# A change to a kernel

A Trainium2 kernel in Tile for eight cores. Each change is traced through the code before it is run; then its result is given, and at the end why.

## The inputs

From the reference program:

~~~python
kernel_name = 'mk_adj_preln_d4_adj_r2_9d6167'
~~~

The reference program's inputs, by name, type and shape, before any split over the cores:

~~~text
x: bfloat16 [4096, 128]
adj: bfloat16 [4096, 4096]
L0_gnn_t: bfloat16 [1]
L0_gnn_alpha: bfloat16 [1]
L0_gnn_W: bfloat16 [128, 128]
L0_gnn_b: bfloat16 [128]
L1_gnn_ff0_w: bfloat16 [2, 128, 128]
L1_gnn_ff1_w: bfloat16 [2, 128, 128]
L1_gnn_attn_w: bfloat16 [2, 256]
L1_gnn_g1: bfloat16 [128]
L1_gnn_b1: bfloat16 [128]
L1_gnn_g2: bfloat16 [128]
L1_gnn_b2: bfloat16 [128]
L2_gnn_cmt_weight: bfloat16 [4096]
L2_gnn_W: bfloat16 [128, 128]
L2_gnn_a: bfloat16 [256]
~~~

## The kernel

This version passes the check below.

~~~python
import math
from concourse import mybir
import concourse.bass as bass
BF = mybir.dt.bfloat16
F32 = mybir.dt.float32
ALU = mybir.AluOpType
ACT = mybir.ActivationFunctionType
GROUPS = [list(range(8))]
PW = 134
NA = 4
CLAMP = 25.0
NEG = 9007199254740992.0
SYNC = mybir.DependencyInfo(mybir.DependencyClass.Sync, mybir.DependencyReason.DATA)
def input_shard_spec():
    return {"x": (("core_a", "core_b", "hbm"), None)}
def kernel(tc, ins, outs):
    nc = tc.nc
    V, S, G, T = nc.vector, nc.scalar, nc.gpsimd, nc.tensor
    adj, x = ins["adj"], ins["x"]
    fpool = tc.sbuf_pool(name="fl", bufs=1)
    with fpool as fp:
        flag = fp.tile([1, 1], mybir.dt.int32, name="flag")
        network(tc, ins, outs, False, flag)
        unsafe = nc.values_load_multi_w_load_instructions(flag[0:1, 0:1], min_val=0, max_val=1)[1][0]
        with tc.If(unsafe > 0):
            network(tc, ins, outs, True, flag)
def network(tc, ins, outs, safe, flag):
    nc = tc.nc
    V, S, G, T = nc.vector, nc.scalar, nc.gpsimd, nc.tensor
    adj, x = ins["adj"], ins["x"]
    with tc.sbuf_pool(name="sb", bufs=1) as sb, tc.sbuf_pool(name="wk", bufs=2) as wk, \
            tc.psum_pool(name="pacc", bufs=1) as pacc, tc.psum_pool(name="pm", bufs=4) as pm:
        def bank(dt=F32, n=512):
            return pm.tile([128, n], dt, name="bank")
        def acc4():
            return [pacc.tile([128, 512], F32, name=f"acc{i}") for i in range(4)]
        S.preload_act_table_set("natural_log_exp_and_others")
        x_own = sb.tile([128, 4, 128], BF, name="x_own")
        nc.scalar.dma_start(out=x_own[:], in_=x[:, :].rearrange("(p q) f -> p q f", q=4))
        w0 = sb.tile([128, 128], BF, name="w0")
        nc.scalar.dma_start(out=w0[:], in_=ins["L0_gnn_W"][:, :])
        al = sb.tile([128, 1], BF, name="al")
        nc.sync.dma_start(out=al[:], in_=ins["L0_gnn_alpha"][:].unsqueeze(0).broadcast_to((128, 1)))
        bb = sb.tile([128, 128], BF, name="bb")
        nc.scalar.dma_start(out=bb[:], in_=ins["L0_gnn_b"][:].unsqueeze(0).broadcast_to((128, 128)))
        pid = nc.sync.partition_id()
        vpid = nc.vector.partition_id()
        arow = adj[bass.ds(pid * 512, 512), :].rearrange("(p q) c -> p q c", q=4)
        ccol = adj[:, bass.ds(pid * 512, 512)].rearrange("(r p q) c -> r p q c", r=8, q=4)
        A, a_dma = [], []
        for c in range(8):
            t = sb.tile([128, 4, 512], BF, name=f"A{c}", tag=f"A{c}")
            a_dma.append(nc.sync.dma_start(out=t[:], in_=arow[:, :, c * 512:(c + 1) * 512]))
            A.append(t)
        ident = sb.tile([128, 128], BF, name="ident")
        V.memset(ident[:], 0.0)
        G.affine_select(out=ident[:], in_=ident[:], pattern=[[-1, 128]], compare_op=ALU.not_equal, fill=1.0, base=0, channel_multiplier=1)
        cst = sb.tile([128, 5], F32, name="cst")
        V.memset(cst[:, 0:1], 1e-5)
        V.memset(cst[:, 1:2], 1e-10)
        V.memset(cst[:, 2:3], -1.0)
        V.memset(cst[:, 3:4], 4e-5)
        V.memset(cst[:, 4:5], -1.0 - math.log(2.0))
        eps, eps2, m1, eps4, melu = (cst[:, i:i + 1] for i in range(5))
        bad = sb.tile([128, 31], F32, name="bad")
        one_row = sb.tile([1, 128], BF, name="one_row")
        G.memset(one_row[:], 1.0)
        tiny_row = sb.tile([1, 129], BF, name="tiny_row")
        G.memset(tiny_row[:], 0.0)
        G.memset(tiny_row[:, 128:129], 1e-30)
        if safe:
            ident32 = sb.tile([128, 128], F32, name="ident32")
            V.tensor_copy(ident32[:], ident[:])
        def load_small(ap, shape, name):
            t = sb.tile(shape, BF, name=name)
            nc.gpsimd.dma_start(out=t[:], in_=ap)
            return t
        ff0 = load_small(ins["L1_gnn_ff0_w"][:, :, :].rearrange("k o f -> o k f"), [128, 2, 128], "ff0")
        ff1 = load_small(ins["L1_gnn_ff1_w"][:, :, :].rearrange("k o f -> o k f"), [128, 2, 128], "ff1")
        w2 = load_small(ins["L2_gnn_W"][:, :], [128, 128], "w2")
        aw = sb.tile([128, 2, 2], BF, name="aw")
        a2 = sb.tile([128, 2], BF, name="a2")
        gb = sb.tile([128, 4], BF, name="gb")
        with nc.allow_non_contiguous_dma(reason="tiny vectors"):
            nc.gpsimd.dma_start(out=aw[:], in_=ins["L1_gnn_attn_w"][:, :].rearrange("k (s c) -> c k s", s=2))
            nc.gpsimd.dma_start(out=a2[:], in_=ins["L2_gnn_a"][:].rearrange("(s c) -> c s", s=2))
            for i, n in enumerate(["g1", "b1", "g2", "b2"]):
                nc.gpsimd.dma_start(out=gb[:, i:i + 1], in_=ins["L1_gnn_" + n][:].unsqueeze(1))
        def bc(t):
            return t.unsqueeze(2).broadcast_to((128, 4, 128))
        def stats(src, mv, q):
            st = wk.tile([128, 6], F32, name="st", bufs=4)
            V.bn_stats(st[:], src)
            V.bn_aggr(mv[:, q, :], st[:])
        def add_mean(out, a, b, sign):
            t = wk.tile([128, 2], F32, name="rowsum", bufs=4)
            V.scalar_tensor_tensor(out=out, in0=a, scalar=1.0, in1=b, op0=ALU.mult, op1=ALU.add, accum_out=t[:, 0:1])
            V.tensor_scalar(out=t[:, 1:2], in0=t[:, 0:1], scalar1=sign / 128, scalar2=None, op0=ALU.mult)
            return t[:, 1:2]
        def exchange(evs, emit):
            with tc.collective(replica_groups=GROUPS, shared_outs=[e[:] for e in evs], sems=len(evs)) as cc:
                incs = [cc.remote_dma_broadcast_einops(e[:], emit(i), remote_sem=cc.sems[i], repeat="R p f -> S p R f") for i, e in enumerate(evs)]
                for i, e in enumerate(evs):
                    cc.wait_inc(cc.sems[i], incs[i], acquire=[e[:]])
        def evset(name, w=PW, n=4):
            return [sb.tile([128, 8, w], BF, name=f"{name}{i}", tag=f"ev{w}_{i}", bufs=2 if w == PW else 1) for i in range(n)]
        def rsqrt(mvv, name, bias, scale=1.0):
            sd = wk.tile([128, 4], F32, name="sd")
            S.activation(out=sd[:], in_=mvv, func=ACT.Ln, bias=bias, scale=scale)
            rs = sb.tile([128, 4], F32, name=name)
            S.activation(out=rs[:], in_=sd[:], func=ACT.Exp, scale=-0.5)
            return rs
        p = bank(BF, 128)
        T.transpose(p[:], w0[:], ident[:])
        w0T = sb.tile([128, 128], BF, name="w0T")
        S.copy(w0T[:], p[:])
        al2 = sb.tile([128, 2], F32, name="al2")
        V.tensor_copy(al2[:, 0:1], al[:])
        V.tensor_scalar(out=al2[:, 1:2], in0=al2[:, 0:1], scalar1=-1.0, scalar2=1.0, op0=ALU.mult, op1=ALU.add)
        ab = sb.tile([128, 2, 128], F32, name="ab")
        V.tensor_scalar(out=ab[:, 0, :], in0=bb[:], scalar1=al2[:, 0:1], scalar2=None, op0=ALU.mult)
        al1e = sb.tile([128, 1], F32, name="al1e")
        V.tensor_scalar(out=al1e[:], in0=al2[:, 1:2], scalar1=1e-30, scalar2=None, op0=ALU.add)
        V.tensor_scalar(out=ab[:, 1, :], in0=bb[:], scalar1=al1e[:], scalar2=None, op0=ALU.mult)
        mv0 = sb.tile([128, 4, 2], F32, name="mv0")
        g0 = sb.tile([128, 4, 128], BF, name="g0")
        for q in range(4):
            stats(x_own[:, q, :], mv0, q)
            V.tensor_scalar(out=g0[:, q, :], in0=x_own[:, q, :], scalar1=mv0[:, q, 0:1], scalar2=0.0, op0=ALU.subtract, op1=ALU.max)
        rs0 = rsqrt(mv0[:, :, 1], "rs0", eps)
        ra = sb.tile([128, 2, 4], F32, name="ra")
        V.tensor_scalar(out=ra[:, 0, :], in0=rs0[:], scalar1=al2[:, 0:1], scalar2=None, op0=ALU.mult)
        V.tensor_scalar(out=ra[:, 1, :], in0=rs0[:], scalar1=al2[:, 1:2], scalar2=None, op0=ALU.mult)
        pay0 = sb.tile([128, 4, PW], BF, name="pay0")
        own0 = sb.tile([128, 4, PW], BF, name="own0")
        V.tensor_copy(pay0[:, :, 128:129], al2[:, 0:1].unsqueeze(1).broadcast_to((128, 4, 1)))
        V.tensor_copy(own0[:, :, 128:129], al1e[:].unsqueeze(1).broadcast_to((128, 4, 1)))
        V.memset(pay0[:, :, 129:PW], 0.0)
        ev0 = evset("ev0")
        pt = bank(BF, 512)
        pv0 = bank()
        for q in range(4):
            T.transpose(pt[:, q * 128:(q + 1) * 128], g0[:, q, :], ident[:])
        gT0 = sb.tile([128, 512], BF, name="gT0")
        V.tensor_copy(gT0[:, 0:256], pt[:, 0:256])
        S.copy(gT0[:, 256:512], pt[:, 256:512])
        for q in range(4):
            T.matmul(pv0[:, q * 128:(q + 1) * 128], gT0[:, q * 128:(q + 1) * 128], w0T[:], start=True, stop=True)
        def emit0(q):
            last = V.scalar_tensor_tensor(out=pay0[:, q, 0:128], in0=pv0[:, q * 128:(q + 1) * 128], scalar=ra[:, 0, q:q + 1], in1=ab[:, 0, :], op0=ALU.mult, op1=ALU.add)
            if q == 3:
                for c in range(NA, 8):
                    tc.add_manual_dep(a_dma[c].ins, last.ins.name, SYNC, reason="broadcast first")
            return pay0[:, q, :]
        exchange(ev0, emit0)
        for q in range(4):
            V.scalar_tensor_tensor(out=own0[:, q, 0:128], in0=pv0[:, q * 128:(q + 1) * 128], scalar=ra[:, 1, q:q + 1], in1=ab[:, 1, :], op0=ALU.mult, op1=ALU.add)
        adjT = sb.tile([128, 32, 512], BF, name="adjT", tag="adjT")[:]
        maskP = sb.tile([128, 33, 512], BF, name="maskP")
        maskT = maskP[:, 0:32, :]
        Av = [t[:].rearrange("i q (p s) -> i q s p", s=4) for t in A]
        o0 = acc4()
        def l0_mm(r, s, q):
            T.matmul(o0[q][:, 0:129], adjT[:, s * 8 + r, q * 128:(q + 1) * 128], ev0[s][:, r, 0:129], start=False, stop=r == 7 and s == 3)
        def l0_tr(r):
            for h in range(2):
                pb = bank(BF, 1024)
                for j in range(2):
                    for q in range(4):
                        T.transpose(pb[:, j * 512 + q * 128:j * 512 + (q + 1) * 128], Av[r][:, q, 2 * h + j, :], ident[:])
                dst = adjT.rearrange("p (s r) i -> p r s i", r=8)[:, r, 2 * h:2 * h + 2, :]
                if (2 * r + h) % 5 in (1, 3):
                    S.copy(dst, pb[:].rearrange("p (s i) -> p s i", s=2))
                else:
                    V.tensor_copy(dst, pb[:].rearrange("p (s i) -> p s i", s=2))
        def l0_mask(r):
            by_r = [t.rearrange("p (s r) i -> p r s i", r=8)[:, r] for t in (maskT, adjT)]
            V.tensor_scalar(out=by_r[0], in0=by_r[1], scalar1=0.0, scalar2=None, op0=ALU.is_gt)
        order = tc.manual_schedule(engines={mybir.EngineType.PE, mybir.EngineType.DVE, mybir.EngineType.Activation})
        order.__enter__()
        for r in range(4):
            l0_tr(r)
        l0_mask(0)
        for q in range(4):
            T.matmul(o0[q][:, 0:129], ident[:], own0[:, q, 0:129], start=True, stop=False)
        def tr(in_, name):
            p = bank(BF, 128)
            T.transpose(p[:], in_, ident[:])
            t = sb.tile([128, 128], BF, name=name)
            S.copy(t[:], p[:])
            return t
        g32 = sb.tile([128, 4], F32, name="g32")
        V.tensor_copy(g32[:], gb[:])
        Lg = sb.tile([128, 128], BF, name="Lg")
        Lc = sb.tile([128, 128], BF, name="Lc")
        tmpw = wk.tile([128, 128], F32, name="tmpw", bufs=1)
        V.tensor_sub(tmpw[:], ident[:], ident[:, 127:128].broadcast_to((128, 128)))
        V.tensor_scalar(out=Lg[:], in0=tmpw[:], scalar1=g32[:, 0:1], scalar2=None, op0=ALU.mult)
        V.tensor_copy(Lg[:, 127:128], gb[:, 1:2])
        V.tensor_scalar(out=tmpw[:], in0=ident[:], scalar1=-1.0 / 128, scalar2=None, op0=ALU.add)
        V.tensor_scalar(out=Lc[:], in0=tmpw[:], scalar1=g32[:, 0:1], scalar2=None, op0=ALU.mult)
        C2 = sb.tile([128, 128], BF, name="C2")
        V.tensor_copy(C2[:], tmpw[:])
        b1rep = sb.tile([128, 128], BF, name="b1rep")
        V.tensor_copy(b1rep[:], gb[:, 1:2].broadcast_to((128, 128)))
        b2rep = sb.tile([128, 128], BF, name="b2rep")
        V.tensor_copy(b2rep[:], gb[:, 3:4].broadcast_to((128, 128)))
        Wp, ff1c, br1 = [], [], []
        wc = sb.tile([128, 4], BF, name="wc")
        gbias = sb.tile([128, 2], F32, name="gbias")
        gsum = sb.tile([128, 2], F32, name="gsum")
        def weights_k(k):
            R = sb.tile([128, 130], BF, name=f"R{k}")
            yield
            p = bank(BF, 128)
            T.transpose(p[:], ff0[:, k, :], ident[:])
            S.copy(R[:, 0:128], p[:])
            yield
            p = bank(F32, 2)
            T.matmul(p[:], ff0[:, k, :], aw[:, k, :], start=True, stop=True)
            V.tensor_copy(R[:, 128:130], p[:])
            yield
            p = bank(F32, 128)
            T.matmul(p[:], Lg[:], R[:, 0:128], start=True, stop=True)
            W = sb.tile([128, 129], BF, name=f"Wp{k}")
            S.copy(W[:, 0:128], p[:])
            V.tensor_copy(W[:, 128:129], ident[:, 127:128])
            Wp.append(W)
            yield
            p = bank(F32, 4)
            T.matmul(p[:, 0:2], Lc[:], R[:, 128:130], start=True, stop=True)
            V.tensor_copy(wc[:, k:4:2], p[:, 1::-1] if False else p[:, 0:2])
            yield
            p = bank(F32, 4)
            T.matmul(p[:, 0:2], b1rep[:], R[:, 128:130], start=True, stop=True)
            cs2 = wk.tile([128, 2], F32, name="cs2")
            V.tensor_copy(cs2[:], p[:, 0:2])
            V.tensor_tensor(out=gsum[:, k:k + 1], in0=cs2[:, 0:1], in1=cs2[:, 1:2], op=ALU.add)
            yield
            fT = tr(ff1[:, k, :], f"ff1T{k}")
            yield
            fg = wk.tile([128, 128], BF, name="fg")
            V.tensor_scalar(out=fg[:], in0=fT[:], scalar1=g32[:, 2:3], scalar2=None, op0=ALU.mult)
            yield
            p = bank(F32, 128)
            T.matmul(p[:], C2[:], fg[:], start=True, stop=True)
            fc = sb.tile([128, 129], BF, name=f"ff1c{k}")
            S.copy(fc[:, 0:128], p[:])
            G.memset(fc[:, 128:129], 1.0 / 128)
            ff1c.append(fc)
            yield
            p = bank(F32, 128)
            T.matmul(p[:], b2rep[:], fT[:], start=True, stop=True)
            br = sb.tile([128, 128], F32, name=f"br{k}")
            V.tensor_scalar(out=br[:], in0=p[:], scalar1=1.0, scalar2=0.5, op0=ALU.add, op1=ALU.mult)
            br1.append(br)
        W2 = sb.tile([128, 130], BF, name="W2")
        def weights_post():
            V.tensor_scalar(out=gbias[:], in0=gsum[:], scalar1=CLAMP, scalar2=-CLAMP, op0=ALU.min, op1=ALU.max)
            V.tensor_tensor(out=bad[:, 0:2], in0=gsum[:], in1=gbias[:], op=ALU.not_equal)
            V.tensor_scalar(out=gbias[:], in0=gbias[:], scalar1=0.99, scalar2=None, op0=ALU.mult)
            yield
            w2T = tr(w2[:], "w2T")
            yield
            V.tensor_copy(W2[:, 0:128], w2[:])
            yield
            p = bank(F32, 2)
            T.matmul(p[:], w2T[:], a2[:], start=True, stop=True)
            V.tensor_copy(W2[:, 128:130], p[:])
        wk0, wk1, wpost = weights_k(0), weights_k(1), weights_post()
        def wstep():
            next(wk0, None)
            next(wk1, None)
        for s in range(4):
            for r in range(4):
                for q in range(4):
                    l0_mm(r, s, q)
            if s == 3:
                l0_tr(4)
            wstep()
            l0_mask(s + 1) if s < 3 else None
        for r in range(4, 6):
            l0_tr(r + 1)
            wstep()
            for q in range(4):
                for s in range(4):
                    l0_mm(r, s, q)
            l0_mask(r)
            wstep()
        l0_tr(7)
        wstep()
        l0_mask(6)
        l0_mask(7)
        msave = sb.tile([128, 4, 128], BF, name="msave")
        mown = maskP[:].rearrange("p a b -> p (a b)").rearrange("p (s x) -> p s x", s=4)[:, :, bass.ds(vpid * 512, 128)]
        V.tensor_copy(msave[:], mown)
        V.tensor_tensor(out=mown, in0=msave[:], in1=ident[:].unsqueeze(1).broadcast_to((128, 4, 128)), op=ALU.max)
        for _ in wk0:
            pass
        for _ in wk1:
            pass
        for _ in wpost:
            pass
        for q in range(4):
            for r in (6, 7):
                for s in range(4):
                    l0_mm(r, s, q)
        order.__exit__(None, None, None)
        C = []
        for r in range(8):
            t = sb.tile([128, 4, 512], BF, name=f"C{r}", tag=f"A{r}")
            nc.sync.dma_start(out=t[:], in_=ccol[r])
            C.append(t)
        dinv = sb.tile([128, 4], F32, name="dinv")
        x1 = sb.tile([128, 4, 128], F32, name="x1")
        mv1 = sb.tile([128, 4, 2], F32, name="mv1")
        g1 = sb.tile([128, 4, 128], BF, name="g1")
        gT1 = sb.tile([128, 512], BF, name="gT1")
        pt = bank(BF, 512)
        pd = bank(F32, 16)
        pdv = pd[:].rearrange("p (q n) -> p q n", n=4)
        sg = sb.tile([128, 2, 4], F32, name="sg")
        mg = sb.tile([128, 4], F32, name="mg")
        order = tc.manual_schedule(engines={mybir.EngineType.DVE, mybir.EngineType.Activation})
        order.__enter__()
        def x1_relu(q):
            V.reciprocal(dinv[:, q:q + 1], o0[q][:, 128:129])
            t2 = wk.tile([128, 128], F32, name="t2", bufs=4)
            S.activation(out=t2[:], in_=o0[q][:, 0:128], func=ACT.Relu, scale=dinv[:, q:q + 1])
            return t2
        t2 = x1_relu(0)
        for q in range(4):
            sl = slice(q * 128, (q + 1) * 128)
            m = add_mean(x1[:, q, :], t2[:], x_own[:, q, :], -1.0)
            if q < 3:
                t2 = x1_relu(q + 1)
            stats(x1[:, q, :], mv1, q)
            S.activation(out=g1[:, q, :], in_=x1[:, q, :], func=ACT.Relu, bias=m, accum_out=sg[:, 0, q:q + 1])
            T.transpose(pt[:, sl], g1[:, q, :], ident[:])
            junk = wk.tile([128, 128], BF, name="junk")
            V.scalar_tensor_tensor(out=junk[:], in0=g1[:, q, :], scalar=1.0, in1=g1[:, q, :], op0=ALU.mult, op1=ALU.mult, accum_out=sg[:, 1, q:q + 1])
            S.copy(gT1[:, sl], pt[:, sl])
            T.matmul(pd[:, 4 * q:4 * q + 4], gT1[:, sl], wc[:], start=True, stop=True)
        V.tensor_scalar(out=mg[:], in0=sg[:, 0, :], scalar1=1.0 / 128, scalar2=None, op0=ALU.mult)
        wv = wk.tile([128, 4], F32, name="wv")
        mg2 = wk.tile([128, 4], F32, name="mg2")
        V.scalar_tensor_tensor(out=mg2[:], in0=sg[:, 0, :], scalar=-1.0 / 16384, in1=sg[:, 0, :], op0=ALU.mult, op1=ALU.mult)
        V.scalar_tensor_tensor(out=mg2[:], in0=mv1[:, :, 1], scalar=1e-5, in1=mg2[:], op0=ALU.mult, op1=ALU.add)
        V.scalar_tensor_tensor(out=wv[:], in0=sg[:, 1, :], scalar=1.0 / 128, in1=mg2[:], op0=ALU.mult, op1=ALU.add)
        order.__exit__(None, None, None)
        r2 = rsqrt(wv[:], "r2", eps2)
        ds = sb.tile([128, 4, 4], F32, name="ds")
        V.tensor_tensor(out=ds[:], in0=pdv[:, :, 0:4], in1=r2[:].unsqueeze(2).broadcast_to((128, 4, 4)), op=ALU.mult)
        dsc = sb.tile([128, 4, 4], F32, name="dsc")
        V.tensor_scalar(out=dsc[:], in0=ds[:], scalar1=CLAMP, scalar2=-CLAMP, op0=ALU.min, op1=ALU.max)
        pay1 = sb.tile([128, 2, 4, PW], BF, name="pay1")
        dv = ds[:, :, 2:4].rearrange("p q k -> p k q").unsqueeze(3)
        Fp = sb.tile([128, 4, 2], F32, name="Fp")
        S.activation(out=Fp[:], in_=dsc[:, :, 2:4], func=ACT.Exp, scale=0.01)
        rF = sb.tile([128, 4, 2], F32, name="rF")
        V.tensor_tensor(out=rF[:], in0=Fp[:], in1=r2[:].unsqueeze(2).broadcast_to((128, 4, 2)), op=ALU.mult)
        G.memset(pay1[:, :, :, 128:133], 0.0)
        G.tensor_copy(pay1[:, :, :, 129:130], dv)
        G.tensor_tensor(out=pay1[:, :, :, 130:131], in0=dv, in1=pay1[:, :, :, 129:130], op=ALU.subtract)
        S.activation(out=pay1[:, :, :, 133:134], in_=dsc[:, :, 2:4].rearrange("p q k -> p k q").unsqueeze(3), func=ACT.Exp, scale=0.99)
        S.activation(out=pay1[:, :, :, 127:128], in_=Fp[:].rearrange("p q k -> p k q").unsqueeze(3), func=ACT.Copy)
        ev1 = [evset("ev1a"), evset("ev1b")]
        Gc = sb.tile([128, 2, 4], BF, name="Gc")
        for k in range(2):
            S.activation(out=Gc[:, k, :], in_=dsc[:, :, k], func=ACT.Exp, scale=0.99, bias=gbias[:, k:k + 1])
        def emit1(i):
            k, q = i // 4, i % 4
            V.tensor_scalar(out=pay1[:, k, q, 0:127], in0=g1[:, q, 0:127], scalar1=mg[:, q:q + 1], scalar2=rF[:, q, k:k + 1], op0=ALU.subtract, op1=ALU.mult)
            return pay1[:, k, q, :]
        exchange(ev1[0] + ev1[1], emit1)
        V.tensor_tensor(out=bad[:, 2:18], in0=ds[:].rearrange("p q n -> p (q n)"), in1=dsc[:].rearrange("p q n -> p (q n)"), op=ALU.not_equal)
        Gk = []
        for k in range(2):
            ps = bank()
            for q in range(4):
                T.matmul(ps[:, q * 128:(q + 1) * 128], Gc[:, k, q:q + 1].broadcast_to((128, 128)), ident[:], start=True, stop=True)
            g = sb.tile([128, 512], BF, name=f"G{k}")
            S.copy(g[:], ps[:])
            Gk.append(g)
        rs1 = rsqrt(mv1[:, :, 1], "rs1", eps)
        h1 = sb.tile([128, 4, 128], BF, name="h1")
        x1m = sb.tile([128, 4, 128], F32, name="x1m")
        for q in range(4):
            G.tensor_scalar(out=h1[:, q, :], in0=g1[:, q, :], scalar1=rs1[:, q:q + 1], scalar2=1.0, op0=ALU.mult, op1=ALU.mult)
        G.tensor_scalar(out=x1m[:], in0=x1[:], scalar1=1.0, scalar2=-1.0, op0=ALU.mult, op1=ALU.add)
        RELU, RELUP, POOL, DVE = "relu", "relu+pool", "pool", "dve"
        KINDS1 = [RELUP, RELU, DVE, RELUP, DVE, RELUP, DVE, DVE]
        ORDER1 = [1, 2, 0, 4, 3, 6, 7, 5]
        KINDS2 = [RELU, POOL, DVE, RELU, POOL, RELU, DVE, DVE]
        ORDER2 = [0, 2, 3, 1, 5, 6, 7, 4]
        if not safe:
            TPa = sb.tile([128, 32, 512], BF, name="TPa", tag="adjT")
            TPb = sb.tile([128, 16, 512], BF, name="TPb")
            slots = [TPa[:, 4 * i:4 * i + 4, :] for i in range(8)] + [TPb[:, 4 * i:4 * i + 4, :] for i in range(4)]
        used = [0]
        def group_mask(i):
            return maskT[:, i * 4:i * 4 + 4, :]
        def head_slots(H, kinds):
            out = {}
            for i in range(8):
                out[i] = slots[used[0] % 12]
                used[0] += 1
            for i in range(8):
                if kinds[i] == RELU:
                    V.tensor_tensor(out=out[i], in0=H[:].unsqueeze(1).broadcast_to((128, 4, 512)), in1=group_mask(i), op=ALU.mult)
            return out
        def produce(H, ev, sl, kinds):
            for i in range(8):
                s, h = i // 2, i % 2
                for j in range(4):
                    c = ev[s][:, 4 * h + j, 132:134].bitcast(F32)
                    if kinds[i] in (RELU, RELUP):
                        S.activation(out=sl[i][:, j, :], in_=sl[i][:, j, :] if kinds[i] == RELU else H[:], func=ACT.Relu, scale=c, bias=m1)
                    else:
                        V.tensor_scalar(out=sl[i][:, j, :], in0=H[:], scalar1=c, scalar2=1.0, op0=ALU.mult, op1=ALU.max)
                if kinds[i] != RELU:
                    (V if kinds[i] == DVE else G).tensor_tensor(out=sl[i], in0=sl[i], in1=group_mask(i), op=ALU.mult)
        def safe_tiles(s_col, gsum_col, ev, alpha):
            def rows(col, name):
                hl = wk.tile([128, 2, 4], BF, name="hl")
                V.tensor_copy(hl[:, 0, :], col)
                V.tensor_tensor(out=hl[:, 1, :], in0=col, in1=hl[:, 0, :], op=ALU.subtract)
                pr = bank()
                for q in range(4):
                    for h in range(2):
                        T.matmul(pr[:, q * 128:(q + 1) * 128], hl[:, h, q:q + 1].broadcast_to((128, 128)), ident[:], start=h == 0, stop=h == 1)
                out = wk.tile([128, 512], F32, name=name, bufs=1)
                V.tensor_copy(out[:], pr[:])
                return out
            sf = wk.tile([128, 4], F32, name="sf")
            if gsum_col is None:
                V.tensor_copy(sf[:], s_col)
            else:
                V.tensor_scalar(out=sf[:], in0=s_col, scalar1=gsum_col, scalar2=None, op0=ALU.add)
            srow = rows(sf[:], "srow")
            dd = wk.tile([128, 2, 32], F32, name="dd")
            for s in range(4):
                V.tensor_tensor(out=dd[:, 0, s * 8:s * 8 + 8], in0=ev[s][:, :, 129], in1=ev[s][:, :, 130], op=ALU.add)
            V.tensor_scalar(out=dd[:, 1, :], in0=dd[:, 0, :], scalar1=CLAMP, scalar2=-CLAMP, op0=ALU.min, op1=ALU.max)
            V.tensor_scalar(out=dd[:, 1, :], in0=dd[:, 1, :], scalar1=-alpha, scalar2=None, op0=ALU.mult)
            def logits(t):
                e = wk.tile([128, 512], F32, name="sf_e")
                V.tensor_scalar(out=e[:], in0=srow[:], scalar1=dd[:, 0, t:t + 1], scalar2=None, op0=ALU.add)
                V.scalar_tensor_tensor(out=e[:], in0=e[:], scalar=alpha, in1=e[:], op0=ALU.mult, op1=ALU.max)
                V.tensor_tensor(out=e[:], in0=e[:], in1=maskT[:, t, :], op=ALU.mult)
                n = wk.tile([128, 512], F32, name="sf_n")
                V.tensor_scalar(out=n[:], in0=maskT[:, t, :], scalar1=NEG, scalar2=-NEG, op0=ALU.mult, op1=ALU.add)
                V.tensor_tensor(out=e[:], in0=e[:], in1=n[:], op=ALU.add)
                return e
            m = wk.tile([128, 512], F32, name="sf_m", bufs=1)
            V.memset(m[:], -NEG)
            for t in range(32):
                V.tensor_tensor(out=m[:], in0=m[:], in1=logits(t)[:], op=ALU.max)
            mx = wk.tile([128, 4], F32, name="sf_mx")
            pr = bank()
            for q in range(4):
                T.transpose(pr[:, q * 128:(q + 1) * 128], m[:, q * 128:(q + 1) * 128], ident32[:])
            V.tensor_reduce(out=mx[:], in_=pr[:].rearrange("p (q j) -> p q j", q=4), axis=mybir.AxisListType.X, op=ALU.max)
            mrow = rows(mx[:], "mrow")
            for t in range(32):
                e = logits(t)
                V.tensor_tensor(out=e[:], in0=e[:], in1=mrow[:], op=ALU.subtract)
                V.tensor_scalar(out=e[:], in0=e[:], scalar1=-200.0, scalar2=None, op0=ALU.max)
                P = wk.tile([128, 512], BF, name="sf_P")
                S.activation(out=P[:], in_=e[:], func=ACT.Exp, bias=dd[:, 1, t:t + 1])
                yield P[:], ev[t // 8], t, t == 31
        def attend(H, s_col, gsum_col, ev, alpha, kinds, order):
            if safe:
                yield from safe_tiles(s_col, gsum_col, ev, alpha)
                return
            sl = head_slots(H, kinds)
            produce(H, ev, sl, kinds)
            seq = [("M", i, j) for i in range(8) if kinds[i] in (RELU, RELUP) for j in range(4)]
            seq += [("P", i, j) for i in order for j in range(4)]
            for n, (kind, i, j) in enumerate(seq):
                t = 4 * i + j
                yield (maskT[:, t, :] if kind == "M" else sl[i][:, j, :]), ev[t // 8], t, n == len(seq) - 1
        o1 = acc4()
        xacc = x1m
        m2 = {}
        mv2 = sb.tile([128, 4, 2], F32, name="mv2")
        g2 = sb.tile([128, 4, 128], BF, name="g2")
        for k in range(2):
            for n, (tile, ev, t, last) in enumerate(attend(Gk[k], ds[:, :, k], gsum[:, k:k + 1], ev1[k], 0.01, KINDS1, ORDER1)):
                T.matmul(o1[k][:], ev[:, t % 8, 0:128], tile, start=n == 0, stop=last)
            ob = wk.tile([128, 512], BF, name="ob")
            pp = [bank(F32, 258) for _ in range(2)]
            sqa = sb.tile([128, 4], F32, name=f"sqa{k}")
            vara = sb.tile([128, 4], F32, name=f"vara{k}")
            rz = wk.tile([128, 4], F32, name="rz")
            att = wk.tile([128, 4, 128], BF, name="att")
            pt = bank(BF, 512)
            aT = wk.tile([128, 512], BF, name="aT")
            pf = [bank(F32, 258) for _ in range(2)]
            pfq = [pf[q // 2][:, (q % 2) * 129:(q % 2) * 129 + 129] for q in range(4)]
            for q in range(4):
                sl = slice(q * 128, (q + 1) * 128)
                S.copy(ob[:, sl], o1[k][:, sl])
                pq = pp[q // 2][:, (q % 2) * 129:(q % 2) * 129 + 129]
                T.matmul(pq, ob[:, sl], Wp[k][:], start=True, stop=True)
                V.reciprocal(rz[:, q:q + 1], pq[:, 128:129])
                V.scalar_tensor_tensor(out=att[:, q, :], in0=pq[:, 0:128], scalar=rz[:, q:q + 1], in1=h1[:, q, :], op0=ALU.mult, op1=ALU.add)
                T.transpose(pt[:, sl], att[:, q, :], ident[:])
                S.copy(aT[:, sl], pt[:, sl])
                T.matmul(pfq[q], aT[:, sl], ff1c[k][:], start=True, stop=True)
                junk = wk.tile([128, 128], BF, name="junk")
                S.activation(out=junk[:], in_=att[:, q, :], func=ACT.Square, scale=128.0 ** -0.5, accum_out=sqa[:, q:q + 1])
            for h in range(2):
                ma = wk.tile([128, 2], F32, name="ma", bufs=4)
                V.tensor_copy(ma[:], pf[h][:].rearrange("p (q n) -> p q n", n=129)[:, :, 128])
                V.tensor_tensor(out=ma[:], in0=ma[:], in1=ma[:], op=ALU.mult)
                V.tensor_tensor(out=vara[:, 2 * h:2 * h + 2], in0=sqa[:, 2 * h:2 * h + 2], in1=ma[:], op=ALU.subtract)
            ra1 = rsqrt(vara[:], f"ra1_{k}", eps4, 4.0)
            xn = sb.tile([128, 4, 128], F32, name=f"xn{k}")
            for q in range(4):
                sl = slice(q * 128, (q + 1) * 128)
                yy = wk.tile([128, 128], F32, name="yy", bufs=4)
                V.scalar_tensor_tensor(out=yy[:], in0=pfq[q][:, 0:128], scalar=ra1[:, q:q + 1], in1=br1[k][:], op0=ALU.mult, op1=ALU.add)
                e = wk.tile([128, 128], F32, name="e", bufs=4)
                S.activation(out=e[:], in_=yy[:], func=ACT.Exp, bias=melu, scale=2.0)
                V.scalar_tensor_tensor(out=yy[:], in0=e[:], scalar=0.5, in1=yy[:], op0=ALU.min, op1=ALU.max)
                if k == 0:
                    G.tensor_tensor(out=xn[:, q, :], in0=yy[:], in1=xacc[:, q, :], op=ALU.add)
                else:
                    m2[q] = add_mean(xn[:, q, :], yy[:], xacc[:, q, :], -1.0)
            xacc = xn
        x2 = xacc
        V.tensor_copy(mown, msave[:])
        pt = bank(BF, 512)
        gT2 = sb.tile([128, 512], BF, name="gT2")
        pv = [bank(F32, 260) for _ in range(2)]
        for q in range(4):
            sl = slice(q * 128, (q + 1) * 128)
            S.activation(out=g2[:, q, :], in_=x2[:, q, :], func=ACT.Relu, bias=m2[q])
            stats(x2[:, q, :], mv2, q)
            T.transpose(pt[:, sl], g2[:, q, :], ident[:])
            S.copy(gT2[:, sl], pt[:, sl])
            T.matmul(pv[q // 2][:, (q % 2) * 130:(q % 2) * 130 + 130], gT2[:, sl], W2[:], start=True, stop=True)
        rs2 = rsqrt(mv2[:, :, 1], "rs2", eps)
        ds2 = sb.tile([128, 4, 2], F32, name="ds2")
        for hq in range(2):
            V.tensor_tensor(out=ds2[:, 2 * hq:2 * hq + 2, :], in0=pv[hq][:].rearrange("p (q n) -> p q n", n=130)[:, :, 128:130],
                            in1=rs2[:, 2 * hq:2 * hq + 2].unsqueeze(2).broadcast_to((128, 2, 2)), op=ALU.mult)
        dsc2 = sb.tile([128, 4, 2], F32, name="dsc2")
        V.tensor_scalar(out=dsc2[:], in0=ds2[:], scalar1=CLAMP, scalar2=-CLAMP, op0=ALU.min, op1=ALU.max)
        pay2 = sb.tile([128, 4, PW], BF, name="pay2")
        G.memset(pay2[:, :, 131:133], 0.0)
        G.tensor_copy(pay2[:, :, 129:130], ds2[:, :, 1:2])
        G.tensor_tensor(out=pay2[:, :, 130:131], in0=ds2[:, :, 1:2], in1=pay2[:, :, 129:130], op=ALU.subtract)
        Fp2 = sb.tile([128, 4], F32, name="Fp2")
        S.activation(out=Fp2[:], in_=dsc2[:, :, 1], func=ACT.Exp, scale=0.2)
        rF2 = sb.tile([128, 4], F32, name="rF2")
        V.tensor_tensor(out=rF2[:], in0=Fp2[:], in1=rs2[:], op=ALU.mult)
        S.activation(out=pay2[:, :, 133:134], in_=dsc2[:, :, 1:2], func=ACT.Exp, scale=0.8)
        S.activation(out=pay2[:, :, 128:129], in_=Fp2[:].unsqueeze(2), func=ACT.Copy)
        Gc2 = sb.tile([128, 4], BF, name="Gc2")
        S.activation(out=Gc2[:], in_=dsc2[:, :, 0], func=ACT.Exp, scale=0.8)
        ev2 = evset("ev2")
        def emit2(q):
            V.tensor_scalar(out=pay2[:, q, 0:128], in0=pv[q // 2][:, (q % 2) * 130:(q % 2) * 130 + 128], scalar1=rF2[:, q:q + 1], scalar2=None, op0=ALU.mult)
            return pay2[:, q, :]
        exchange(ev2, emit2)
        V.tensor_tensor(out=bad[:, 18:26], in0=ds2[:].rearrange("p q n -> p (q n)"), in1=dsc2[:].rearrange("p q n -> p (q n)"), op=ALU.not_equal)
        ps = bank()
        for q in range(4):
            T.matmul(ps[:, q * 128:(q + 1) * 128], Gc2[:, q:q + 1].broadcast_to((128, 128)), ident[:], start=True, stop=True)
        G2 = sb.tile([128, 512], BF, name="G2")
        S.copy(G2[:], ps[:])
        o2 = acc4()
        for q in range(4):
            T.matmul(o2[q][:, 0:129], one_row[:], tiny_row[:], start=True, stop=False)
        for tile, ev, t, last in attend(G2, ds2[:, :, 0], None, ev2, 0.2, KINDS2, ORDER2):
            for q in range(4):
                T.matmul(o2[q][:, 0:129], tile[:, q * 128:(q + 1) * 128], ev[:, t % 8, 0:129], start=False, stop=last)
        x3 = sb.tile([128, 4, 128], F32, name="x3")
        mv3 = sb.tile([128, 4, 2], F32, name="mv3")
        g3 = sb.tile([128, 4, 128], BF, name="g3")
        for q in range(4):
            oo = o2[q]
            V.tensor_scalar(out=bad[:, 26 + q:27 + q], in0=oo[:, 128:129], scalar1=1e-20, scalar2=None, op0=ALU.is_lt)
            rz2 = wk.tile([128, 1], F32, name="rz2", bufs=4)
            V.reciprocal(rz2[:], oo[:, 128:129])
            rl = wk.tile([128, 128], F32, name="rl", bufs=4)
            S.activation(out=rl[:], in_=oo[:, 0:128], func=ACT.Relu, scale=rz2[:])
            V.tensor_tensor(out=x3[:, q, :], in0=rl[:], in1=x2[:, q, :], op=ALU.add)
            stats(x3[:, q, :], mv3, q)
            V.tensor_scalar(out=g3[:, q, :], in0=x3[:, q, :], scalar1=mv3[:, q, 0:1], scalar2=0.0, op0=ALU.subtract, op1=ALU.max)
        pay3 = sb.tile([128, 4, PW], BF, name="pay3")
        G.memset(pay3[:], 1.0)
        V.tensor_reduce(out=bad[:, 30:31], in_=bad[:, 0:30], axis=mybir.AxisListType.X, op=ALU.max)
        V.tensor_copy(pay3[:, 3, 129:130], bad[:, 30:31])
        ev3 = evset("ev3")
        sd3 = sb.tile([128, 4], F32, name="sd3")
        rs3 = sb.tile([128, 4], F32, name="rs3")
        def emit3(q):
            S.activation(out=sd3[:, q:q + 1], in_=mv3[:, q, 1:2], func=ACT.Ln, bias=eps)
            S.activation(out=rs3[:, q:q + 1], in_=sd3[:, q:q + 1], func=ACT.Exp, scale=-0.5)
            V.tensor_scalar(out=pay3[:, q, 0:128], in0=g3[:, q, :], scalar1=rs3[:, q:q + 1], scalar2=None, op0=ALU.mult)
            return pay3[:, q, :]
        exchange(ev3, emit3)
        if not safe:
            badc = wk.tile([128, 1], BF, name="badc")
            V.tensor_reduce(out=badc[:], in_=ev3[3][:, :, 129], axis=mybir.AxisListType.X, op=ALU.max)
            pb = bank(BF, 128)
            T.transpose(pb[0:1, :], badc[:], ident[:])
            V.tensor_reduce(out=flag[:], in_=pb[0:1, :], axis=mybir.AxisListType.X, op=ALU.max)
        o3 = acc4()
        Cv = [t[:].rearrange("p s (c q) -> p s q c", q=4) for t in C]
        def l3_mm(s, q):
            for r in range(8):
                T.matmul(o3[q][:, 0:129], Cv[r][:, s, q, :], ev3[s][:, r, 0:129], start=s == 0 and r == 0, stop=s == 3 and r == 7)
        pay4 = sb.tile([128, 4, 128], BF, name="pay4")
        ev4 = evset("ev4", 256, 2)
        oview = outs[0].rearrange("(r p h q) f -> h p r (q f)", r=8, h=2, q=2)
        def emit4(h):
            for s in range(4):
                for q in (2 * h, 2 * h + 1):
                    l3_mm(s, q)
            for q in (2 * h, 2 * h + 1):
                z = wk.tile([128, 1], F32, name="z", bufs=4)
                V.tensor_scalar(out=z[:], in0=o3[q][:, 128:129], scalar1=0.0, scalar2=None, op0=ALU.is_equal)
                d = wk.tile([128, 1], F32, name="d", bufs=4)
                V.tensor_tensor(out=d[:], in0=o3[q][:, 128:129], in1=z[:], op=ALU.add)
                V.reciprocal(d[:], d[:])
                ci = wk.tile([128, 1], F32, name="ci", bufs=4)
                V.tensor_tensor(out=ci[:], in0=d[:], in1=z[:], op=ALU.subtract)
                V.scalar_tensor_tensor(out=pay4[:, q, :], in0=o3[q][:, 0:128], scalar=ci[:], in1=x3[:, q, :], op0=ALU.mult, op1=ALU.add)
            return pay4[:, 2 * h:2 * h + 2, :].rearrange("p q f -> p (q f)")
        exchange(ev4, emit4)
        for h in range(2):
            (nc.sync if h == 0 else nc.scalar).dma_start(out=oview[h], in_=ev4[h][:])
~~~

## The check

Each version is built for the chip and then run in the instruction-level simulator with its race detector on. The run must end, and the outputs must be finite and agree with the reference within bounds. A version can fail by a data race, a semaphore race, a deadlock, NaN or inf, wrong values, a read of memory that it has not written, or a refusal by the build. The simulator fills memory that was never written with NaN and refuses most reads of bytes that still belong to an earlier tile. Tile gives a tile its slot at its first write; tiles of one tag take their slots in the order in which the code first writes them, while other ready work may be reordered; a deadlock over slots is found when the kernel is built. The race detector takes semaphore waits and drains, with what follows from them, as order. Queue order serves between TensorE's matmuls and transposes, except in the row-tile case below; on another engine it does not order a compute instruction's write after an earlier compute instruction's read, whatever the distance. It also counts as data races, when nothing orders them, two engines on one PSUM bank and 32-partition quadrant, reads included; two matmuls from different row tiles of one tiling mode into one bank and quadrant; and two Pool instructions in which different Q7 cores both read or both write the same 16 partitions, the cores being counted from each operand's start partition. A wait on an engine's compute instruction covers its earlier compute instructions. Most reads of SBUF or PSUM bytes last written under another tensor's name are refused, padding included.

## Change 1, to the kernel above

~~~diff
--- before.py
+++ after.py
@@ -389,8 +389,8 @@
             G.tensor_scalar(out=h1[:, q, :], in0=g1[:, q, :], scalar1=rs1[:, q:q + 1], scalar2=1.0, op0=ALU.mult, op1=ALU.mult)
         G.tensor_scalar(out=x1m[:], in0=x1[:], scalar1=1.0, scalar2=-1.0, op0=ALU.mult, op1=ALU.add)
         RELU, RELUP, POOL, DVE = "relu", "relu+pool", "pool", "dve"
-        KINDS1 = [RELUP, RELU, DVE, RELUP, DVE, RELUP, DVE, DVE]
-        ORDER1 = [1, 2, 0, 4, 3, 6, 7, 5]
+        KINDS1 = [RELUP, RELUP, RELUP, DVE, DVE, RELU, DVE, DVE]
+        ORDER1 = [3, 4, 0, 5, 6, 1, 7, 2]
         KINDS2 = [RELU, POOL, DVE, RELU, POOL, RELU, DVE, DVE]
         ORDER2 = [0, 2, 3, 1, 5, 6, 7, 4]
         if not safe:
@@ -469,12 +469,16 @@
                 P = wk.tile([128, 512], BF, name="sf_P")
                 S.activation(out=P[:], in_=e[:], func=ACT.Exp, bias=dd[:, 1, t:t + 1])
                 yield P[:], ev[t // 8], t, t == 31
-        def attend(H, s_col, gsum_col, ev, alpha, kinds, order):
+        def prepare(H, ev, kinds):
+            if safe:
+                return None
+            sl = head_slots(H, kinds)
+            produce(H, ev, sl, kinds)
+            return sl
+        def attend(sl, s_col, gsum_col, ev, alpha, kinds, order):
             if safe:
                 yield from safe_tiles(s_col, gsum_col, ev, alpha)
                 return
-            sl = head_slots(H, kinds)
-            produce(H, ev, sl, kinds)
             seq = [("M", i, j) for i in range(8) if kinds[i] in (RELU, RELUP) for j in range(4)]
             seq += [("P", i, j) for i in order for j in range(4)]
             for n, (kind, i, j) in enumerate(seq):
@@ -485,8 +489,9 @@
         m2 = {}
         mv2 = sb.tile([128, 4, 2], F32, name="mv2")
         g2 = sb.tile([128, 4, 128], BF, name="g2")
+        sl1 = [prepare(Gk[k], ev1[k], KINDS1) for k in range(2)]
         for k in range(2):
-            for n, (tile, ev, t, last) in enumerate(attend(Gk[k], ds[:, :, k], gsum[:, k:k + 1], ev1[k], 0.01, KINDS1, ORDER1)):
+            for n, (tile, ev, t, last) in enumerate(attend(sl1[k], ds[:, :, k], gsum[:, k:k + 1], ev1[k], 0.01, KINDS1, ORDER1)):
                 T.matmul(o1[k][:], ev[:, t % 8, 0:128], tile, start=n == 0, stop=last)
             ob = wk.tile([128, 512], BF, name="ob")
             pp = [bank(F32, 258) for _ in range(2)]
@@ -572,9 +577,10 @@
         G2 = sb.tile([128, 512], BF, name="G2")
         S.copy(G2[:], ps[:])
         o2 = acc4()
+        sl2 = prepare(G2, ev2, KINDS2)
         for q in range(4):
             T.matmul(o2[q][:, 0:129], one_row[:], tiny_row[:], start=True, stop=False)
-        for tile, ev, t, last in attend(G2, ds2[:, :, 0], None, ev2, 0.2, KINDS2, ORDER2):
+        for tile, ev, t, last in attend(sl2, ds2[:, :, 0], None, ev2, 0.2, KINDS2, ORDER2):
             for q in range(4):
                 T.matmul(o2[q][:, 0:129], tile[:, q * 128:(q + 1) * 128], ev[:, t % 8, 0:129], start=False, stop=last)
         x3 = sb.tile([128, 4, 128], F32, name="x3")
~~~

### Trace

1. Hunks in diff order.
 - Hunk 1: `KINDS1` becomes `[RELUP, RELUP, RELUP, DVE, DVE, RELU, DVE, DVE]` and `ORDER1` becomes `[3, 4, 0, 5, 6, 1, 7, 2]`. These choose the producing engine and the consuming order of the eight 4-tile groups in `TPa`/`TPb`.
 - Hunk 2: `head_slots` and `produce` move out of `attend` into `prepare`, which returns the slot dictionary `sl`. `attend` now takes `sl` in place of `H`.
 - Hunk 3: `sl1 = [prepare(Gk[k], ev1[k], KINDS1) for k in range(2)]` runs before the `for k` loop. It touches the 12 slots, `used[0]`, `Gk` and `ev1`.
 - Hunk 4: `sl2 = prepare(G2, ev2, KINDS2)` stands before the seed matmuls into `o2`, and `attend` gets `sl2`.

2. Hunk 1, coverage. `ORDER1` holds 3, 4, 0, 5, 6, 1, 7, 2: each of 0..7 once. `seq` has "M" entries for groups 0, 1, 2, 5 (16 tiles) and "P" entries for all 8 groups (32 tiles), 48 in all. `last` falls at n = 47, which is group 2, j = 3. `start=n == 0` falls on M, group 0, j = 0. The accumulation group in `o1[k]` is opened once and closed once.

3. Hunk 1, arithmetic. Does each kind still give mask · max(cH, 1)?
 - RELUP: `S.activation(... H[:] ..., func=ACT.Relu, scale=c, bias=m1)` gives relu(cH − 1). The Pool multiply by `group_mask(i)` and the "M" pass then add the mask, so mask · max(cH, 1) results.
 - RELU (group 5): H · mask is written first, then relu(c·H·mask − 1). It is zero where the mask is zero, and the "M" pass supplies the rest.
 - DVE: max(cH, 1) times mask, with no "M" pass.

 All three agree. The Pool multiplies read and write SBUF only, which suits an engine that cannot reach PSUM. The kinds alone are harmless.

4. Hunk 2, the safe path. With `safe` true, `slots` is undefined, but `prepare` returns None before `head_slots` is called. `attend` then yields from `safe_tiles` and never reads `sl`. No unbound name is met, and `H` is no longer named inside `attend`.

5. Hunk 3, slot numbers by hand. `slots` has 8 entries from `TPa` and 4 from `TPb`: 12. `out[i] = slots[used[0] % 12]` with `used[0]` starting at 0.
 - Head 0, used 0..7: group i goes to slot i. Groups 0..7 sit in slots 0..7, all of `TPa`.
 - Head 1, used 8..15: groups 0, 1, 2, 3 go to slots 8, 9, 10, 11 (`TPb`), and groups 4, 5, 6, 7 to slots 0, 1, 2, 3.

 Two live heads need 16 slots and there are 12. Question: do head 0's readers of slots 0..3 come before head 1's writes?

6. Order in the code before the change. `attend` for k = 0 ran `produce`, and its matmuls were issued as the generator yielded. Only then did k = 1 call `head_slots`. Head 1's writes into slots 0..3 therefore followed head 0's reads in program order, as a write after a read that the tracked dependencies hold.

7. Order after the change. The list comprehension runs to its end before the loop. The program order is: head 0 writes slots 0..7, then head 1 writes slots 8..11 and 0..3, then head 0's 48 matmuls, then head 1's. Dependencies are derived from the order in which accesses are traced. Head 1's writes to slots 0..3 are ordered after head 0's writes there, and head 0's matmuls are ordered after head 1's writes. Nothing is unordered; the ordered result is simply that head 0's data is gone.

8. Which data is read. Head 0, entry n = 16 is ("P", 3, 0), tile t = 12. It yields `sl[3][:, 0, :]`, slot 3, which now holds head 1's group 7, j = 0, tile 28. The matmul pairs it with `ev1[0][1][:, 4, 0:128]`, the payload of tile 12. Next, ("P", 4, 0) reads slot 4, untouched and right. ("P", 0, j) reads slot 0, holding head 1's group 4. ("P", 1, j) reads slot 1, holding group 5, and the last four, ("P", 2, j), read slot 2, holding group 6. So 16 of head 0's 32 weight tiles belong to another head and to other source rows. Head 1's own groups 4..7 are intact in slots 0..3, so `o1[1]` is formed from the right weights.

9. Does it stay finite? Every slot was written under the same tile names `TPa` and `TPb`, so no stale or unwritten read arises. The overwritten weights are non-negative finite products, and groups 0, 1, 2 still add their masks. Column 127 of the payload is `Fp`, an exponential of a clamped value, so the sums stay positive where neighbours exist. `V.reciprocal(rz...)` gets a finite, normally nonzero argument: groups 4..7 are right and include many neighbours. No NaN follows.

10. Could the error be hidden or repaired? The flag `bad` is built from `gsum`, `ds`, `ds2` and the layer 2 denominators; none of these compares weights. The safe rerun is thus not triggered by the overwrite itself, though `ds2` and the layer 2 denominators are computed after it and would set the flag if the corruption took them past their limits. Weights in `o1[0]` use the wrong adjacency columns for half of the sources, with the self-loop diagonal lost or misplaced as well. The result passes through `Wp[0]`, the normalisation and `ff1c[0]` into `xn0`, then into `x2` and the output. The tolerance is not printed, but half of one head's neighbourhood being wrong is not a rounding-sized change.

11. Hunk 3, other hazards. `prepare` takes no `bank` and no `wk` tile, so no tag order in those pools changes. `TPa` with tag "adjT" is still first written after all uses of `adjT`, as `l0_mm` and `l0_mask` are traced far earlier. No slot cycle appears.

12. Hunk 4. `used[0]` is 16 at layer 2 and goes to 23: slots 4..11. All layer 1 matmuls on these are traced before `prepare(G2, ...)`, and layer 2 has only one head, so 8 groups fit in 12 slots. The seed `T.matmul(o2[q][:, 0:129], one_row[:], tiny_row[:], start=True...)` shares no bytes with the slots. This move is sound.

13. Weighing. The kinds, the safe path and hunk 4 close. The one fault is certain on every schedule: head 1's groups 4..7 overwrite slots 0..3 before head 0's matmuls read them, because both `prepare` calls precede both consumers with 16 groups in 12 slots. Since dependencies follow the traced order, a race or deadlock is not expected; the version should build, run to its end, and give finite outputs that disagree with the reference.

Verdict before the run: it gives wrong values (chance of passing: 4 in 100).

### Result

The version produced NaN or inf.

~~~text
concourse.bass_interp.WorkerFailure: Worker process crashed during simulation: 5 (exit code 1), 6 (exit code 1), 8 (exit code 1)
Worker 5 raised bass_rust.NonfiniteError: rz_978 has 8 nonfinite elements, 6.25%
(The other workers' errors are in this exception's `raised`, and on stderr.)
~~~

## Trying a fix

Steps 5 to 8 found it: slots 0..3 are overwritten before head 0 reads them. The 8 nonfinite elements of `rz_978` are likely reciprocals of zero sums, their only neighbours in lost group 3. Head 1's groups 4..7 must follow head 0's matmuls; 16 slots would cost another 16 KiB.

~~~diff
--- before.py
+++ after.py
@@ -401,15 +401,15 @@
         def group_mask(i):
             return maskT[:, i * 4:i * 4 + 4, :]
-        def head_slots(H, kinds):
+        def head_slots(H, kinds, groups):
             out = {}
-            for i in range(8):
+            for i in groups:
                 out[i] = slots[used[0] % 12]
                 used[0] += 1
-            for i in range(8):
+            for i in groups:
                 if kinds[i] == RELU:
                     V.tensor_tensor(out=out[i], in0=H[:].unsqueeze(1).broadcast_to((128, 4, 512)), in1=group_mask(i), op=ALU.mult)
             return out
         def produce(H, ev, sl, kinds):
-            for i in range(8):
+            for i in sl:
                 s, h = i // 2, i % 2
                 for j in range(4):
@@ -470,8 +470,8 @@
                 S.activation(out=P[:], in_=e[:], func=ACT.Exp, bias=dd[:, 1, t:t + 1])
                 yield P[:], ev[t // 8], t, t == 31
-        def prepare(H, ev, kinds):
+        def prepare(H, ev, kinds, groups=range(8)):
             if safe:
                 return None
-            sl = head_slots(H, kinds)
+            sl = head_slots(H, kinds, groups)
             produce(H, ev, sl, kinds)
             return sl
@@ -490,8 +490,10 @@
         mv2 = sb.tile([128, 4, 2], F32, name="mv2")
         g2 = sb.tile([128, 4, 128], BF, name="g2")
-        sl1 = [prepare(Gk[k], ev1[k], KINDS1) for k in range(2)]
+        sl1 = [prepare(Gk[k], ev1[k], KINDS1, range(8 - 4 * k)) for k in range(2)]
         for k in range(2):
             for n, (tile, ev, t, last) in enumerate(attend(sl1[k], ds[:, :, k], gsum[:, k:k + 1], ev1[k], 0.01, KINDS1, ORDER1)):
                 T.matmul(o1[k][:], ev[:, t % 8, 0:128], tile, start=n == 0, stop=last)
+            if k == 0 and not safe:
+                sl1[1].update(prepare(Gk[1], ev1[1], KINDS1, range(4, 8)))
             ob = wk.tile([128, 512], BF, name="ob")
             pp = [bank(F32, 258) for _ in range(2)]
~~~

Twelve groups now fill slots 0..11 before the loop. Head 1's groups 4..7 take slots 0..3 only after head 0's 48 matmuls are traced, so its writes wait for those reads. No tile is added, and layer 2 still takes slots 4..11. The safe path prepares nothing. What remains is a fault that the zero denominators hid, perhaps in ordering across engines; the tracked dependencies make that unlikely. Chance of passing: 91 in 100.

The patched version passed the check.

The run confirms that ordering head 1's groups 4..7 after head 0's reads cures the fault; that the zero sums came from group 3 rests on the code, as the message prints no operands, and the patched version was not run on a chip. It keeps the new kinds and most of the early preparation, but gives up preparing four of the 16 groups ahead. Four more slots would keep those if SBUF has room for them, which was not counted or tried.

## Why change 1 failed

Dependencies follow traced order, so a slot's next writer must be traced after its readers. Before the change each head's `head_slots` and `produce` ran inside `attend`, and head 1 wrote after head 0's reads. Group 3 is `DVE` and has no "M" entry, so nothing else carries its mask; the diagonal lies there for q = 1 on cores r = 4..7.

On a chip head 0's weights would be overwritten in the same order, so the output would be wrong there too (not run).

The trace in hindsight. Steps 5 to 8 found the overwrite; step 9 went wrong. It said "groups 4..7 are right and include many neighbours" and closed NaN or inf on that. The many neighbours were assumed for every row; no printed line gives such a minimum, and the only source the code forces is the diagonal, put in by `V.tensor_tensor(out=mown, ... op=ALU.max)`.

Its sentence that "the sums stay positive where neighbours exist" is false for a row whose only neighbours lie in group 3. Asking per group which mask survives would have shown that a zero sum is possible; whether a row has one depends on the adjacency, which is not printed. Step 9 itself noted that groups 0, 1 and 2 add their masks and did not ask about group 3. Step 10 even said the self-loop was "lost or misplaced". The finding in step 13 should therefore have ranked inf, met at `rz`, before wrong values at the output. The patched version needs no such question, since head 0's groups are all intact when they are read.

To carry over. When a change moves all producers ahead of all consumers over a rotating slot list, count the slots, and then follow the lost data into any reciprocal: check whether the entry that keeps each row's sum above zero, here the diagonal, can be among what is overwritten.
